# A change to a kernel

A Trainium2 kernel in raw Bass. Each change is traced through the code before it is run; then its result is given, and at the end why.

## The inputs

From the reference program:

~~~python
kernel_name = 'mk_decoder_postln_d1_seqx_r4_e0d5b6'
~~~

The reference program's inputs, by name, type and shape:

~~~text
x: float32 [2, 1024, 256]
ctx_1024: float32 [2, 77, 256]
mask_BxSxS2_ik1: int32 [2, 1024, 77]
L0_attn_Wq: float32 [256, 256]
L0_attn_Wk: float32 [256, 256]
L0_attn_Wv: float32 [256, 256]
L0_xattn_Wq: float32 [256, 256]
L0_xattn_bq: float32 [256]
L0_xattn_Wk: float32 [256, 256]
L0_xattn_bk: float32 [256]
L0_xattn_Wv: float32 [256, 256]
L0_xattn_bv: float32 [256]
L0_xattn_Wo: float32 [256, 256]
L0_xattn_bo: float32 [256]
L0_ffn_Wg: float32 [256, 8]
L0_ffn_bg: float32 [8]
L0_ffn_W1: float32 [8, 256, 512]
L0_ffn_b1: float32 [8, 512]
L0_ffn_W2: float32 [8, 512, 256]
L0_ffn_b2: float32 [8, 256]
L0_ffn_gamma: float32 [256]
L0_ffn_beta: float32 [256]
~~~

## The kernel

This version passes the check below. Parts that the changes do not touch are left out, as marked.

~~~python
from contextlib import ExitStack
import concourse.bass as bass
from concourse import mybir
ALU = mybir.AluOpType
ACT = mybir.ActivationFunctionType
AX_X = mybir.AxisListType.X
F32 = mybir.dt.float32
BF16 = mybir.dt.bfloat16
I32 = mybir.dt.int32
U32 = mybir.dt.uint32
P = 128
B, S, D = 2, 1024, 256
H, HD = 16, 16
SC = 77
NE, F = 8, 512
NT = B * S // P
C2 = D // P
TG = B * S // 512
GH = 4
# ... lines 20 to 26 left out
EPS = 1e-5
INV4 = 0.25
# ... lines 29 to 39 stand in the diff
    _s = 0
    while _s < SC:
        _r = _h * SC + _s
        _n = min(SC - _s, P - _r % P)
        V_RUNS.append((_h, _s, _n, _r // P, _r % P))
        _s += _n
MAXROW = 96
KROWS = 98
AHEAD = 8
AHEAD0 = 3
# ... lines 50 to 58 stand in the diff
HB = (2 * S + NE * (P - 1)) // P
XROWS = HB * P
FILLS = 4
XB, YB = 8, 6
XW = D + 2
RING = 4
LEAD = 6
FREE = 320
def build(nc, t):
    with ExitStack() as ctx:
        def sb(name, shape, dt=F32):
            return ctx.enter_context(nc.sbuf_tensor(name, shape, dt))
        def sem(name):
            return ctx.enter_context(nc.semaphore(name))
        bank = [ctx.enter_context(nc.psum_tensor(f"bank{i}", [P, 512], F32)) for i in range(4, 8)]
        quad = ctx.enter_context(nc.psum_tensor("quad", [P, 4, 512], F32))
        bank = [quad[:, i, :] for i in range(4)] + [b[:, :] for b in bank]
# ... lines 76 to 81 left out
        ident = sb("ident", [P, P])
# ... lines 83 to 86 left out
        before = sb("before", [P, P])
# ... lines 88 to 93 left out
        xres = sb("xres", [P, NT, D])
# ... lines 95 to 98 left out
        xrow = attn_all[:, :].bitcast(BF16).rearrange("p (n d) -> p n d", d=2 * XW)
# ... lines 100 to 124 left out
        start_of = sb("start_of", [P, 2, HB], I32)
# ... lines 126 to 132 stand in the diff
        maski = cap[:, :, :].bitcast(I32)
# ... lines 134 to 138 left out
        b1 = sb("b1", [P, NE, FC])
# ... lines 140 to 142 left out
        def sb1(name, shape, dt=F32):
            return first.enter_context(nc.sbuf_tensor(name, shape, dt))
# ... lines 145 to 160 left out
        def sbe(name, shape, dt=F32):
            return early.enter_context(nc.sbuf_tensor(name, shape, dt))
# ... lines 163 to 173 left out
        def sb2(name, shape, dt=F32):
            return second.enter_context(nc.sbuf_tensor(name, shape, dt))
        x1T = sb2("x1T", [P, C2, 512])
# ... lines 177 to 186 stand in the diff
        xb = xb32[:, :, :].bitcast(BF16)
# ... lines 188 to 193 left out
        b2 = sb("b2", [P, NE, D])
# ... lines 195 to 204 left out
        neg_hi, neg_parts, neg_turned, neg_rows = map(sem, ("neg_hi", "neg_parts", "neg_turned", "neg_rows"))
        neg_loaded = sem("neg_loaded")
        scores_ready, probs_ready, probs_used = map(sem, ("scores_ready", "probs_ready", "probs_used"))
        o_copied, o_turned, o_recip, o_normed = map(sem, ("o_copied", "o_turned", "o_recip", "o_normed"))
        out_stored = sem("out_stored")
# ... lines 210 to 222 stand in the diff
        pool_chain, xb_done = sem("pool_chain"), sem("xb_done")
        last_done = sem("last_done")
        logits_taken, constants_set, constants_done = sem("logits_taken"), sem("constants_set"), sem("constants_done")
        w_fetched = [sem("w1_fetched"), sem("w2_fetched")]
        out_done = sem("out_done")
        w_split, w_loaded_all, b2_loaded = map(sem, ("w_split", "w_loaded_all", "b2_loaded"))
# ... lines 229 to 231 left out
        chosen_done, ranks_ready, ranks_taken, row_done, start_done, tab_done = map(sem, ("chosen_done", "ranks_ready", "ranks_taken", "row_done", "start_done", "tab_done"))
# ... lines 233 to 237 left out
        yg_loaded = [sem(f"yg_loaded{i}") for i in range(HT // 2)]
        dest_done = sem("dest_done")
        mixed, normed = sem("mixed"), sem("normed")
        tile_loaded = [sem(f"tile_loaded{n}") for n in range(HT)]
        y_weighted, first_scaled, first_done = map(sem, ("y_weighted", "first_scaled", "first_done"))
# ... lines 243 to 245 left out
        START2 = (2, 3, 5)
# ... lines 247 to 254 stand in the diff
        SPREAD1 = [5 + j // 2 if j < HT else 1 + j for j in range(2 * HT)]
        JOBS = [(g, w, half) for b in range(B) for half in range(2) for g in (2 * b, 2 * b + 1) for w in (0, 1)]
        QK_JOBS, V_JOBS, EARLY_JOBS = 4 * TG, 2 * TG, 8
        QK_BANK = [(4, 5, 0, 1)[n % 4] if n < EARLY_JOBS else 7 for n in range(QK_JOBS)]
# ... lines 259 to 261 left out
        V_BANK = [6 + m % 2 for m in range(V_JOBS)]
# ... lines 263 to 274 left out
        def _(sp):
# ... lines 276 to 279 left out
            for g in range(2):
                load_input(g)
                if g == 0:
                    for i, n in enumerate(("wk", "wv")):
                        sp.dma_start(w_in[n][:, :, :], t[n + "T"].rearrange("(c p) n -> p c n", p=P)).then_inc(w_loaded[i + 1], 16)
# ... lines 285 to 291 stand in the diff
                with nc.allow_non_contiguous_dma(reason="the small bias of the experts goes over the partitions"):
                    for dst, src in late:
                        sp.dma_start(dst, src).then_inc(loaded["late_loaded"], 16)
            def store_parts(n):
# ... lines 296 to 298 left out
                for part in range(3):
# ... lines 300 to 308 left out
                    dst = scratch[name][b * 2 + half, kept, :, :].rearrange(layout, h=2, s=512)[g % 2]
# ... lines 310 to 334 left out
            load_negmax(1, 0)
# ... lines 336 to 342 stand in the diff
                if not (last and k == 3):
                    load_negmax(u + 2, k + 1)
                if job_of(u) is not None:
# ... lines 346 to 376 left out
            sp.wait_ge(s2_ready, NT)
# ... lines 378 to 384 stand in the diff
                if m == FETCHED:
                    await_outputs(sp, 0)
                    for i in range(HT // 2):
# ... lines 388 to 397 left out
        def _(pe):
            def project(n, c):
# ... lines 400 to 406 left out
                mm = pe.matmul(bank[QK_BANK[n]], w_in[("wq", "wk")[w]][:, c, half * P:half * P + P], xT[:, c, g * 512:g * 512 + 512],
# ... lines 408 to 503 left out
            def turn_x1(g):
                pe.wait_ge(x1_done, g * 4 + 4)
                if g == 0:
                    pe.wait_ge(loaded["late_loaded"], 16 * LATE)
                    pe.wait_ge(max_taken, UNITS * 16 + 2)
                elif g == 1:
                    pe.wait_ge(o_normed, UNITS + 1)
                elif g > 1:
                    pe.wait_ge(y2_done, g * 4 - 4)
                for c in range(C2):
                    for i in range(4):
                        tr = pe.transpose(bank[X1_BANK[g] + c][:, i * P:i * P + P], x1[:, i, c * P:c * P + P], ident[:, :])
                    tr.then_inc(x1_turned, 1)
            def project_q2(g, half):
                if half == 0:
                    pe.wait_ge(x1T_done, g * 2 + 2)
                for c in range(C2):
                    mm = pe.matmul(bank[Q2_BANK[g] + half], w_in["cwq"][:, c, half * P:half * P + P], x1T[:, c, :], start=(c == 0), stop=(c == C2 - 1))
                mm.then_inc(q2_ready, 1)
            def scores2(n, half):
                g, i = n // 4, n % 4
                if half == 0:
                    if i == 0:
# ... lines 527 to 534 stand in the diff
                                   kbd[rows_, g // 2, half, 2 * e:2 * e + 2, :].rearrange("p h s -> p (h s)"),
                                   start=True, stop=True, skip_group_check=True)
# ... lines 537 to 546 stand in the diff
                        pe.wait_ge(pT_done, m - 1)
                    for k, (half, c) in enumerate(chunks):
                        flat = sc2[:, n % SR, half * HALF:(half + 1) * HALF, :].rearrange("p h s -> p (h s)")
                        tr = pe.transpose(bank[4 + m % 2][0:VROWS[c], k * P:k * P + P], flat[:, c * P:c * P + VROWS[c]], ident[:, :])
                    tr.then_inc(p2_turned, 1)
                    if j:
# ... lines 553 to 573 stand in the diff
                    for c in range(C2):
                        mm = pe.matmul(bank[6 + i // 2][:, (i % 2) * D:(i % 2 + 1) * D], o2T[:, c, i * P:i * P + P], w_in["cwo"][:, c, :],
                                       start=(c == 0), stop=(c == C2 - 1))
                    mm.then_inc(y2_ready, 1)
            def turn_x2(g):
                pe.wait_ge(x2_done, g * 4 + 4)
# ... lines 580 to 585 stand in the diff
                    tr.then_inc(x2_turned, 1)
            def turn_last(c):
                if c == 0:
                    pe.wait_ge(x2_done, NT)
                    pe.wait_ge(tab_done, 1)
                    pe.wait_ge(s2_taken, NT)
                else:
                    pe.wait_ge(x2T_done, 2 * TG - 1)
                for i in range(4):
                    tr = pe.transpose(bank[3][:, i * P:i * P + P], xres[:, NT - 4 + i, c * P:c * P + P], ident[:, :])
                tr.then_inc(x2_turned, 1)
            def logits2(g):
# ... lines 598 to 600 left out
                elif g:
                    pe.wait_ge(logits_taken, g)
                for i in range(4):
                    for c in range(C2):
                        mm = pe.matmul(LOGITS[g][:, i * NE:(i + 1) * NE], x2T[:, c, i * P:(i + 1) * P], wg[:, c, :],
                                       start=(c == 0), stop=(c == C2 - 1))
                mm.then_inc(logits_ready, 1)
            def rank(g):
                h = g // 2
                pe.wait_ge(chosen_done, g + 1)
                if h:
# ... lines 612 to 617 stand in the diff
                    later = chosen[:, 4 * g + i:4 * g + i + 1, :].to_broadcast([P, HT - n, NE])
                    mm = pe.matmul(RANKS[h][:, n + 1:HT + 1, :], ones16[:, :], later, start=(n == 0), stop=True, skip_group_check=True)
                mm.then_inc(ranks_ready, 1)
# ... lines 621 to 626 left out
            def turn_out(u):
# ... lines 628 to 630 left out
                for qt in range(4):
                    tr = pe.transpose(bank[7][:, qt * P:qt * P + P], outT[:, qt * P:qt * P + P], ident[:, :])
# ... lines 633 to 694 left out
            for n in range(NT):
                g, i = n // 4, n % 4
                def next_scores(half):
# ... lines 698 to 732 stand in the diff
                    pe.wait_ge(pT_done, 3 * NT - 1 + m)
                for c in range(4):
                    tr = pe.transpose(bank[4 + m % 2].bitcast(BF16)[:, c * P:(c + 1) * P], xb[:, m % XB, c * P:(c + 1) * P], ident16[:, :])
                tr.then_inc(xb_turned, 1)
# ... lines 737 to 748 left out
            def hidden(m, at, steps):
                terms = [(half, part, c) for c in range(C2) for half, part in ((0, 0), (0, 1), (1, 0))]
                for step in steps:
                    fc, k = step // len(terms), step % len(terms)
                    half, part, c = terms[k]
                    mm = pe.matmul(bank[m % 3][:, fc * P:(fc + 1) * P], w1[half][c][fc][:, bass.ds(at, P)],
# ... lines 755 to 802 left out
        def _(dve):
# ... lines 804 to 872 left out
            def root_moments(lo, hi):
                row = [lnv[:, i, lo:hi] for i in range(8)]
                roots[0] += 1
                dve.wait_ge(root_done, roots[0])
                link(dve.tensor_tensor(row[T0], row[ROOT], row[ROOT], ALU.mult))
                link(dve.scalar_tensor_tensor(row[T0], row[T0], -0.5, row[VAR], ALU.mult, ALU.mult))
                link(dve.scalar_tensor_tensor(row[RSTD], row[T0], 1.5, row[ROOT], ALU.add, ALU.mult))
# ... lines 880 to 894 left out
            def norm_tile(out, n, src=xres):
                return dve.tensor_scalar(out, src[:, bass.ds(n, 1), :].rearrange("p o d -> p (o d)"),
                                         lnv[:, MEAN, bass.ds(n, 1)], lnv[:, RSTD, bass.ds(n, 1)], ALU.subtract, ALU.mult)
            def norm_x1(g):
# ... lines 899 to 901 left out
                for i in range(4):
# ... lines 903 to 909 stand in the diff
                dve.tensor_tensor(sc2[:, n % SR, :, :].rearrange("p (e h) s -> p e h s", e=4),
# ... lines 911 to 925 stand in the diff
                n = NT - 1
# ... lines 927 to 936 stand in the diff
                    n = 4 * g + i
                    if i < 4:
                        dve.wait_ge(y2_ready, (n | 1) + 1)
                        dve.tensor_tensor(xres[:, n, :], bank[6 + i // 2][:, (i % 2) * D:(i % 2 + 1) * D], xres[:, n, :], ALU.add).then_inc(y2_done, 1)
                    if i:
                        dve.wait_ge(y2_done, n)
                        bn = dve.bn_stats(stats[:, n - 1, :], xres[:, n - 1, :])
                return bn
            def norm_x2(g):
                for n in range(4 * g, 4 * g + 4):
                    dve.tensor_scalar(xres[:, n, :], xres[:, n, :], lnv[:, MEAN, n:n + 1], lnv[:, RSTD, n:n + 1],
                                      ALU.subtract, ALU.mult).then_inc(x2_done, 1)
            def top_two(g):
                tiles = slice(4 * g, 4 * g + 4)
# ... lines 951 to 968 left out
            def place(h):
                tiles = slice(HT * h, HT * h + HT)
                count, ends, starts = (blocks[:, i, :] for i in range(3))
                total = ranked[:, HT, :]
                dve.wait_ge(ranks_ready, 2 * h + 2)
                dve.tensor_copy(ranked[:, :, :], RANKS[h]).then_inc(ranks_taken, 1)
                dve.wait_ge(ranks_taken, h + 1)
                link(dve.tensor_tensor(fill[:, :, :], total.rearrange("p (e o) -> p e o", o=1).to_broadcast([P, NE, 8]),
                                       efull[:, :].rearrange("p (o j) -> p o j", o=1).to_broadcast([P, NE, 8]), ALU.is_gt))
                link(dve.tensor_reduce(count, fill[:, :, :], AX_X, ALU.add))
                link(dve.tensor_tensor(fill[:, :, :], upto[:, :, :], count.rearrange("p (o e) -> p o e", o=1).to_broadcast([P, NE, NE]), ALU.mult))
                link(dve.tensor_reduce(ends, fill[:, :, :], AX_X, ALU.add))
                link(dve.tensor_tensor(starts, ends, count, ALU.subtract))
                link(dve.scalar_tensor_tensor(spot[:, :, :], starts.rearrange("p (o e) -> p o e", o=1).to_broadcast([P, HT, NE]), float(P),
                                              ranked[:, 0:HT, :], ALU.mult, ALU.add))
                for j in range(2):
                    ml = dve.tensor_tensor(spots[:, j, :, :], pick[:, j, tiles, :], spot[:, :, :], ALU.mult)
                link(ml)
                link(dve.tensor_reduce(rowf[:, :, tiles], spots[:, :, :, :], AX_X, ALU.add))
                dve.tensor_copy(rowof[:, :, tiles], rowf[:, :, tiles]).then_inc(row_done, 1)
                link(dve.tensor_tensor(past[:, :, :], ends[:, 0:NE - 1].rearrange("p (o e) -> p o e", o=1).to_broadcast([P, HB, NE - 1]),
                                       iota[:, 0:HB].rearrange("p (i o) -> p i o", o=1).to_broadcast([P, HB, NE - 1]), ALU.is_le))
                link(dve.tensor_reduce(table[:, h, :], past[:, :, :], AX_X, ALU.add))
                dve.tensor_scalar(start_of[:, h, :], table[:, h, :], float(P), None, ALU.mult).then_inc(start_done, 1)
                dve.tensor_copy(tab[:, h, :], table[:, h, :]).then_inc(tab_done, 1)
                dve.tensor_tensor(gw[:, tiles, 0], top[:, tiles, 1], top[:, tiles, 0], ALU.subtract).then_inc(gap_done, 1)
            def weigh(h):
                tiles = slice(HT * h, HT * h + HT)
                dve.wait_ge(gap_exp, h + 1)
# ... lines 998 to 1007 stand in the diff
                dve.scalar_tensor_tensor(dest[:, r:r + 1], xtag[:, r, 1:2], table[:, h, i:i + 1], xtag[:, r, 0:1],
                                         ALU.not_equal, ALU.add).then_inc(dest_done, 1)
            def split_hidden(m):
# ... lines 1011 to 1013 left out
                dve.tensor_tensor(hl[:, m % 2, :, :], hid[:, m % 2, :, :], hh[:, m % 2, :, :], ALU.subtract).then_inc(hl_done, 1)
# ... lines 1015 to 1026 left out
            def mix(g, j=None):
                h = g // 2
                tiles = range(4 * g, 4 * g + 4) if j is None else range(4 * g + 2 * j, 4 * g + 2 * j + 2)
# ... lines 1030 to 1048 left out
            def unit(it, k, last):
# ... lines 1050 to 1063 left out
                elif not (last and k == 3):
                    for p in range(AHEAD):
# ... lines 1066 to 1070 left out
                        elif p == 3 and job is not None:
                            split_low(job)
                if last and k == 3:
                    dve.wait_ge(o_normed, UNITS)
                    add_attention(range(KT, KT + 4))
# ... lines 1076 to 1085 stand in the diff
                    dve.wait_ge(o_normed, 2 * KT // 2 + 1)
# ... lines 1087 to 1095 left out
            for n in range(NT):
                g, i = n // 4, n % 4
                if n == 0:
# ... lines 1099 to 1116 stand in the diff
                    start_moments(4 * g - 4, 4 * g)
                if n == 3:
                    root_moments(KT, NT)
# ... lines 1120 to 1143 stand in the diff
            start_moments(NT - 4, NT)
# ... lines 1145 to 1150 left out
            def centre(g):
                root_moments(4 * g, 4 * g + 4)
                for n in range(4 * g, 4 * g + 4):
                    ins = dve.scalar_tensor_tensor(acc[:, n, :], acc[:, n, :], lnv[:, MEAN, n:n + 1], rows["gamma"][:, :], ALU.subtract, ALU.mult)
                link(ins)
            def first_norm(g):
                dve.wait_ge(xb_done, g + 1)
                for n in range(4 * g, 4 * g + 4):
                    ins = dve.scalar_tensor_tensor(acc[:, n, :], acc[:, n, :], lnv[:, RSTD, n:n + 1], xbeta[n // HT][:, n % HT, :], ALU.mult, ALU.add)
                ins.then_inc(normed, 1)
            def last_moments(g):
                lo, hi = 4 * g, 4 * g + 4
                root_moments(lo, hi)
                dve.scalar_tensor_tensor(lnv[:, 6, lo:hi], lnv[:, MEAN, lo:hi], -1.0, lnv[:, RSTD, lo:hi], ALU.mult, ALU.mult).then_inc(mom_done, 1)
            def last_norm(g):
                root_moments(4 * g, 4 * g + 4)
                for n in range(4 * g, 4 * g + 4):
                    dve.tensor_scalar(acc[:, n, :], acc[:, n, :], lnv[:, MEAN, n:n + 1], lnv[:, RSTD, n:n + 1],
                                      ALU.subtract, ALU.mult).then_inc(last_done, 1)
            for m in range(BLOCKS):
# ... lines 1171 to 1174 left out
                if m == 0:
# ... lines 1176 to 1185 stand in the diff
                    place(1)
                elif m == 7:
# ... lines 1188 to 1203 left out
            def mix_weighted(g):
                tiles, own = slice(4 * g, 4 * g + 4), slice(4 * (g % 2), 4 * (g % 2) + 4)
# ... lines 1206 to 1236 left out
        def _(act):
# ... lines 1238 to 1286 left out
            def exp2(n):
                if n < NT - 1:
                    act.wait_ge(s2_shifted, n + 1)
                else:
                    act.wait_ge(last_shifted, 1)
# ... lines 1292 to 1307 stand in the diff
                    act.wait_ge(x1_turned, g * 2 + c + 1)
# ... lines 1309 to 1311 left out
            def keep_q2(g):
                for half in range(2):
                    act.wait_ge(q2_ready, g * 2 + half + 1)
                    if g:
                        act.wait_ge(s2_ready, g * 4)
# ... lines 1317 to 1323 stand in the diff
            def keep_x2(g):
                if g:
                    act.wait_ge(logits_ready, g)
                for c in range(C2):
                    act.wait_ge(x2_turned, 2 * g + c + 1)
                    act.activation(x2T[:, c, :], bank[X2_BANK[g] + c], ACT.Copy).then_inc(x2T_done, 1)
            def keep_high(g):
                for n in range(4 * g, 4 * g + 4):
                    act.activation(xrow[:, n, 0:D], xres[:, n, :], ACT.Copy).then_inc(xrow_done, 1)
# ... lines 1333 to 1366 left out
                unit(3, k, True)
# ... lines 1368 to 1382 stand in the diff
                act.wait_ge(xb_turned, m + 1)
# ... lines 1384 to 1400 left out
            def exp_gap(h):
                act.wait_ge(gap_done, h + 1)
                act.activation(gw[:, HT * h:HT * h + HT, 1], gw[:, HT * h:HT * h + HT, 0], ACT.Exp).then_inc(gap_exp, 1)
            def finish_tiles(g, tiles=range(4)):
                act.wait_ge(mom_done, g + 1)
# ... lines 1406 to 1416 stand in the diff
                    keep_block(m + 2)
# ... lines 1418 to 1420 left out
                elif m == 6:
# ... lines 1422 to 1442 left out
        def _(pool):
# ... lines 1444 to 1469 left out
            def step(ins):
                ins.then_inc(mask_step, 1)
                count[0] += 1
                pool.wait_ge(mask_step, count[0])
            step(pool.memset(one[:, :], 1.0))
            step(pool.memset(power[:, :], -0.5))
            step(pool.memset(vbd[:, :, :, :, :], 0.0))
            pool.memset(ones16[:, :], 1.0).then_inc(constants_done, 1)
# ... lines 1478 to 1483 stand in the diff
            for b in range(B):
                for half in range(2):
                    step(pool.tensor_tensor(kbd[:, b, half, :, :],
                                            k2T[:, half, b * SC:(b + 1) * SC].rearrange("p (o s) -> p o s", o=1).to_broadcast([P, 8, SC]),
                                            block8[:, :].rearrange("p (h o) -> p h o", o=1).to_broadcast([P, 8, SC]), ALU.mult))
            assert count[0] == MASK_STEPS
            def fill_sorted(h, i):
                lo, hi = i * HB // FILLS, (i + 1) * HB // FILLS
                pool.dma_start(xs[h].rearrange("(r p) c -> p r c", p=P)[:, lo:hi, :],
                               blank[:, :].rearrange("p (o c) -> p o c", o=1).to_broadcast([P, hi - lo, XW])).then_inc(filled[h], 16)
            WEIGHTS = ((w1raw, w1two, t["w1"].rearrange("e (c p) f -> e p c f", p=P), w1d),
                       (w2raw, w2two, t["w2"].rearrange("e (c p) f -> e p c f", p=P), w2d))
            def fetch_weights(e, k):
                raw, two, src, dst = WEIGHTS[k]
                pool.dma_start(raw[:, :].rearrange("p (c f) -> p c f", c=src.shape[2]), src[e]).then_inc(w_fetched[k], 16)
            def split_weights(e, k):
                raw, two, src, dst = WEIGHTS[k]
# ... lines 1501 to 1528 left out
            def add_bias2(n):
                pool.wait_ge(x1_done, n // 4 * 4 + 4)
                pool.tensor_tensor(xres[:, n, :], x1[:, n % 4, :], rows["cbo"][:, :], ALU.add).then_inc(x1b_done, 1)
            def scatter(n, j):
                h = n // HT
                pool.wait_ge(row_done, h + 1)
                pool.wait_ge(xlow_done, n + 1)
                pool.indirect_dma_start(xs[h], bass.IndirectOffsetOnAxis(ap=rowof[:, j, n:n + 1], axis=0), xsend[:, n, :], None).then_inc(scattered[h], 16)
            def over_heads(v):
                return v.rearrange("p (h o) -> p h o", o=1).to_broadcast([P, H, SC])
            def shift(n):
# ... lines 1540 to 1583 stand in the diff
                pool.indirect_dma_start(ys[h], bass.IndirectOffsetOnAxis(ap=dest[:, m % XB:m % XB + 1], axis=0), ysb[:, m % YB, :], None, bounds_check=2 * S - 1, oob_is_err=False).then_inc(ys_stored[m % YB], 16)
# ... lines 1585 to 1596 stand in the diff
                        pool.wait_ge(h_ready, m + 4)
                        scatter(HT + j // 2, j % 2)
# ... lines 1599 to 1606 left out
def kernel(**inputs):
# ... lines 1608 to 1614 left out
    arrays = {
# ... lines 1616 to 1618 left out
        "wg": a("L0_ffn_Wg"), "bg": a("L0_ffn_bg"), "w1": a("L0_ffn_W1"), "b1": a("L0_ffn_b1"),
        "w2": a("L0_ffn_W2"), "b2": a("L0_ffn_b2"), "gamma": a("L0_ffn_gamma"), "beta": a("L0_ffn_beta"),
        "x": x, "xT": np.ascontiguousarray(x.T),
        "wqT": np.ascontiguousarray(np.asarray(inputs["L0_attn_Wq"]).T),
        "wkT": np.ascontiguousarray(np.asarray(inputs["L0_attn_Wk"]).T),
# ... lines 1624 to 1629 stand in the diff
    }
    nc = bacc.Bacc("TRN2", target_bir_lowering=False, num_devices=1)
    t = {n: nc.dram_tensor(f"in_{n}", a.shape, mybir.dt.from_np(a.dtype), kind="ExternalInput").ap() for n, a in arrays.items()}
    t["out"] = nc.dram_tensor("out_y", (B * S, D), F32, kind="ExternalOutput").ap()
# ... lines 1634 to 1636 left out
~~~

## The check

Each version is built for the chip and then run in the instruction-level simulator with its race detector on. The run must end, and the outputs must be finite and agree with the reference within bounds. A version can fail by a data race, a semaphore race, a deadlock, NaN or inf, wrong values, a read of memory that it has not written, or a refusal by the build. The simulator fills memory that was never written with NaN and refuses most reads of bytes that still belong to an earlier tile.

## Change 1, to the kernel above

~~~diff
--- before.py
+++ after.py
@@ -29,11 +29,13 @@
 MASKED = -4.0e9
 NO_CAP = 3.0e38
 SR = 4
+PT = 3
 FAR = 3
 HALF = H // 2
 VC = -(-HALF * SC // P)
 VROWS = [min(P, HALF * SC - c * P) for c in range(VC)]
-PAIR_CHUNKS = [(2 * j * SC // P, ((2 * j + 2) * SC - 1) // P) for j in range(HALF // 2)]
+V_HEADS = [(c * P // SC, (c * P + VROWS[c] - 1) // SC + 1) for c in range(VC)]
+OW = HD + 1
 TURNS = [[(h, c) for c in range(VC - 1)] for h in range(2)] + [[(h, VC - 1) for h in range(2)]]
 V_RUNS = []
 for _h in range(HALF):
@@ -50,9 +52,9 @@
 Q_BLOCKS = ((0, 0, 3), (48, 0, 2), (80, 0, 1))
 K_BLOCKS = ((0, 0, 3), (48, 1, 2), (80, 2, 1))
 EC = 17
-MASK_STEPS = 9
+MASK_STEPS = 10
 SOON = 14
-LATE = 6
+LATE = 7
 LOADS = len(Q_BLOCKS) + len(K_BLOCKS)
 FC = F // P
 HT = NT // 2
@@ -126,7 +128,8 @@
         efull = sb("efull", [P, NE])
         upto = sb("upto", [P, NE, NE])
         kbd = sb("kbd", [P, B, 2, 8, SC])
-        vbd = sb("vbd", [P, B, 2, VC, P])
+        vbd = sb("vbd", [P, B, 2, VC, HALF * OW])
+        vone = sb("vone", [P, VC, HALF])
         xbeta = [kbd[:, :, :, :, :].rearrange("p b h e s -> p (b h e s)"), vbd[:, :, :, :, :].rearrange("p b h c q -> p (b h c q)")]
         xbeta = [v[:, 0:HT * D].rearrange("p (n d) -> p n d", d=D) for v in xbeta]
         cap = sb("cap", [P, NT, SC])
@@ -177,10 +180,10 @@
         q2T = sb2("q2T", [P, 2, 512])
         sc2 = sb2("sc2", [P, SR, H, SC])
         max2 = sb2("max2", [P, SR, H])
-        sum2 = sb2("sum2", [P, SR, H])
-        inv2 = sb2("inv2", [P, SR, H])
-        pT = sb2("pT", [P, 2, VC, 512])
+        inv2 = sb2("inv2", [P, 2, H])
+        pT = sb2("pT", [P, 2, VC, PT * P])
         o2T = sb2("o2T", [P, 2, 512])
+        o2n = sb2("o2n", [P, 4, D])
         logits = sb2("logits", [P, NT, NE])
         second.close()
         xb32 = sb("xb", [P, XB, XW])
@@ -210,13 +213,13 @@
         mask_step = sem("mask_step")
         cross_ready, k2_done, v2_done = sem("cross_ready"), sem("k2_done"), sem("v2_done")
         chain, root_wanted, root_done = map(sem, ("chain", "root_wanted", "root_done"))
-        last_shifted, last_divided = sem("last_shifted"), sem("last_divided")
+        last_shifted = sem("last_shifted")
         x1_done, x1_turned, x1T_done, x1b_done = map(sem, ("x1_done", "x1_turned", "x1T_done", "x1b_done"))
         v2_placed, v2_zeroed = sem("v2_placed"), sem("v2_zeroed")
         q2_ready, q2_done = sem("q2_ready"), sem("q2_done")
         s2_ready, s2_taken, s2_max, s2_shifted, p2_exp = map(sem, ("s2_ready", "s2_taken", "s2_max", "s2_shifted", "p2_exp"))
-        s2_summed, s2_recip, p2_done, p2_turned, pT_done = map(sem, ("s2_summed", "s2_recip", "p2_done", "p2_turned", "pT_done"))
-        o2_ready, o2T_done = sem("o2_ready"), sem("o2T_done")
+        p2_turned, pT_done = map(sem, ("p2_turned", "pT_done"))
+        o2_ready, o2_recip, o2_scaled, o2_turned, o2T_done = map(sem, ("o2_ready", "o2_recip", "o2_scaled", "o2_turned", "o2T_done"))
         y2_ready, y2_done = sem("y2_ready"), sem("y2_done")
         x2_done, x2_turned, x2T_done, xrow_done, xlow_done = map(sem, ("x2_done", "x2_turned", "x2T_done", "xrow_done", "xlow_done"))
         logits_ready, gap_done, gap_exp, stat_done, mom_done = map(sem, ("logits_ready", "gap_done", "gap_exp", "stat_done", "mom_done"))
@@ -247,8 +250,9 @@
         LOGITS = [bank[i][:, c:c + 4 * NE] for i, c in ((6, 0), (6, 0), (2, 0), (3, 0))]
         RANKS = [bank[3][:, c:c + (HT + 1) * NE].rearrange("p (n e) -> p n e", e=NE) for c in (FREE, 128)]
         Y_BANK = (6, 7)
-        SCORED = (9, 13)
-        X2_BANK = (6, 6, 0)
+        SCORED = (10, 14)
+        X2_BANK = (6, 6, 2)
+        O2 = [quad[:, half, FREE - 12:FREE - 12 + HALF * OW] for half in range(2)]
         BLOCKS = 2 * HB
         MIX = (HB + 5, HB + 12)
         FETCHED = HB + 9
@@ -285,7 +289,7 @@
                     sp.dma_start(ident[:, :], t["ident"]).then_inc(loaded["const_loaded"], 16)
             def load_late():
                 late = [(w_in[n][:, :, :], t[n].rearrange("(c p) n -> p c n", p=P)) for n in ("cwq", "cwo")]
-                late += [(before[:, :], t["before"]), (b1[:, :, :], t["b1"].rearrange("e (c p) -> p e c", p=P)),
+                late += [(vone[:, :, :], t["vone"].rearrange("p (c h) -> p c h", c=VC)), (before[:, :], t["before"]), (b1[:, :, :], t["b1"].rearrange("e (c p) -> p e c", p=P)),
                          (maski, t["mask"].rearrange("(n p) s -> p n s", p=P)),
                          (xres[:, :, :], t["x"].rearrange("(n p) d -> p n d", p=P))]
                 assert len(late) == LATE
@@ -336,7 +340,7 @@
             sp.wait_ge(v2_done, 1)
             sp.wait_ge(v2_zeroed, 1)
             for h, s0, n, c, row in V_RUNS:
-                sp.dma_start(vbd[row:row + n, :, :, c, h * HD:(h + 1) * HD].rearrange("p b h d -> p (b h) d"),
+                sp.dma_start(vbd[row:row + n, :, :, c, h * OW:h * OW + HD].rearrange("p b h d -> p (b h) d"),
                              v2[s0:s0 + n, :, :].rearrange("p b (h d) -> p (b h) d", h=2)[:, :, h * HD:(h + 1) * HD]).then_inc(v2_placed, 16)
             def sp_unit(it, k, last):
                 u = it * 4 + k
@@ -378,7 +382,7 @@
             sp.wait_ge(q2_ready, 2 * TG)
             for m in range(LEAD):
                 load_block(m)
-            sp.wait_ge(o2_ready, 2 * TG)
+            sp.wait_ge(o2_ready, NT)
             sp.dma_start(b2[:, :, :].rearrange("p e d -> p (e d)"), t["b2"].rearrange("(o e) d -> o (e d)", o=1).to_broadcast([P, NE * D])).then_inc(b2_loaded, 16)
             for m in range(LEAD, BLOCKS):
                 load_block(m)
@@ -527,8 +531,8 @@
                         pe.wait_ge(q2_done, g * 2 + 2)
                     if n:
                         pe.wait_ge(s2_taken, n)
-                    if n == NT - 2:
-                        pe.wait_ge(ranks_taken, 1)
+                    if n > FAR:
+                        pe.wait_ge(o2_scaled, n - FAR + (1 if i == 0 else 0))
                 for e in range(4):
                     rows_ = slice(2 * HD * e, 2 * HD * e + 2 * HD)
                     mm = pe.matmul(bank[e][:, 2 * SC * half:2 * SC * half + 2 * SC], q2T[rows_, half, i * P:i * P + P],
@@ -537,10 +541,7 @@
                 if half == 1:
                     mm.then_inc(s2_ready, 1)
             def turn_probs(n, between):
-                if n < NT - 2:
-                    pe.wait_ge(p2_done, n + 1)
-                else:
-                    pe.wait_ge(last_divided, n - NT + 3)
+                pe.wait_ge(p2_exp, n + 1)
                 for j, chunks in enumerate(TURNS):
                     m = 3 * n + j
                     if m >= 2:
@@ -553,21 +554,30 @@
                         between(j - 1)
                     elif n + FAR in SCORED:
                         logits2(SCORED.index(n + FAR))
-            def values2(g, half, queries=slice(0, 4 * P)):
-                if half == 0:
-                    pe.wait_ge(pT_done, 12 * g + 3 * (queries.stop // P))
-                    pe.wait_ge(q2_done, min(2 * g + 4, 2 * TG))
-                    if g:
-                        pe.wait_ge(y2_done, 4 * g)
-                        pe.wait_ge(x2T_done, min(2 * g, 2 * TG - 4))
-                        pe.wait_ge(logits_taken, min(g, 2))
-                for k in range(2):
-                    for j, chunks in enumerate(PAIR_CHUNKS):
-                        c, out_rows = chunks[k], slice(2 * HD * j, 2 * HD * j + 2 * HD)
-                        mm = pe.matmul(bank[6 + half][out_rows, queries], vbd[0:VROWS[c], g // 2, half, c, out_rows], pT[0:VROWS[c], half, c, queries],
-                                       start=(k == 0), stop=(k == 1), skip_group_check=True)
-                if queries.stop == 4 * P:
-                    mm.then_inc(o2_ready, 1)
+            def values2(n):
+                i, b = n % 4, n // 4 // 2
+                pe.wait_ge(pT_done, 3 * n + 3)
+                pe.wait_ge(s2_taken, n + FAR if i == 1 else min(n + FAR + 1, NT))
+                if n:
+                    pe.wait_ge(o2_scaled, n)
+                for half in range(2):
+                    for c in range(VC):
+                        lo, hi = (0, HALF) if c == 0 else V_HEADS[c]
+                        mm = pe.matmul(O2[half][:, lo * OW:hi * OW], pT[0:VROWS[c], half, c, n % PT * P:n % PT * P + P],
+                                       vbd[0:VROWS[c], b, half, c, lo * OW:hi * OW], start=(c == 0), stop=(c == VC - 1), skip_group_check=True)
+                mm.then_inc(o2_ready, 1)
+            def turn_o2(g, tiles=range(4)):
+                pe.wait_ge(o2_scaled, 4 * g + tiles[-1] + 1)
+                pe.wait_ge(q2_done, min(2 * g + 4, 2 * TG))
+                if g:
+                    pe.wait_ge(y2_done, 4 * g)
+                    pe.wait_ge(x2T_done, min(2 * g, 2 * TG - 4))
+                    pe.wait_ge(logits_taken, min(g, 2))
+                for half in range(2):
+                    for i in tiles:
+                        tr = pe.transpose(bank[6 + half][:, i * P:i * P + P], o2n[:, i, half * P:half * P + P], ident[:, :])
+                    if tiles[-1] == 3:
+                        tr.then_inc(o2_turned, 1)
             def project_o2(g):
                 pe.wait_ge(o2T_done, g * 2 + 2)
                 for i in range(4):
@@ -580,6 +590,7 @@
                 pe.wait_ge(q2_done, min(2 * g + 6, 2 * TG))
                 if g == TG - 2:
                     pe.wait_ge(s2_taken, NT)
+                    pe.wait_ge(ranks_taken, 1)
                 for c in range(C2):
                     for i in range(4):
                         tr = pe.transpose(bank[X2_BANK[g] + c][:, i * P:i * P + P], xres[:, 4 * g + i, c * P:c * P + P], ident[:, :])
@@ -612,6 +623,7 @@
                     pe.wait_ge(logits_taken, TG)
                 if g == 0:
                     pe.wait_ge(constants_done, 2)
+                    pe.wait_ge(s2_taken, NT)
                 for i in range(4):
                     n = 4 * (g % 2) + i
                     pe.matmul(RANKS[h][:, n, :], before16[:, :], chosen[:, 4 * g + i, :], start=(n == 0), stop=True, skip_group_check=True)
@@ -698,35 +710,30 @@
                     if n + FAR < NT:
                         scores2(n + FAR, half)
                 if i == 1 and g < TG - 1:
-                    turn_probs(n, lambda k: [project_q2(g + 1, half) for half in range(2)] if k == 0 else None)
+                    turn_probs(n, lambda k: None)
+                    values2(n)
+                    turn_x1(g + 1)
+                    for half in range(2):
+                        project_q2(g + 1, half)
                     for half in range(2):
                         next_scores(half)
-                elif i == 3 and g < TG - 1:
-                    turn_probs(n, lambda k: None)
-                else:
-                    turn_probs(n, next_scores)
-                if i == 0 and g < TG - 1:
-                    turn_x1(g + 1)
-                if i == 1 and 0 < g < TG - 1:
+                    continue
+                turn_probs(n, next_scores)
+                if i == 0 and g:
+                    turn_o2(g - 1)
+                values2(n)
+                if i == 0 and g:
+                    project_o2(g - 1)
+                if i == 2 and 0 < g < TG - 1:
                     turn_x2(g - 1)
-                if i == 3 and g < TG - 1:
-                    values2(g, 0)
-                    if n == NT - 5:
-                        pe.wait_ge(s2_taken, NT - 2)
-                        rank(0)
-                        rank(1)
-                        values2(g, 1)
-                        next_scores(0)
-                    else:
-                        next_scores(0)
-                        values2(g, 1)
-                    next_scores(1)
-                    project_o2(g)
-                elif n in (NT - 3, NT - 1):
-                    for half in range(2):
-                        values2(g, half, slice((i - 1) * P, (i + 1) * P))
-            turn_x2(TG - 2)
+                if n == NT - 4:
+                    rank(0)
+                    rank(1)
+                elif n == NT - 2:
+                    turn_x2(TG - 2)
+                    turn_o2(TG - 1, range(2))
             logits2(TG - 2)
+            turn_o2(TG - 1, range(2, 4))
             def turn_block(m):
                 pe.wait_ge(xb_loaded[m % XB], 16 * (m // XB) + 16)
                 if m < 2:
@@ -903,7 +910,7 @@
                     n = g * 4 + i
                     dve.tensor_scalar(x1[:, i, :], xres[:, n, :], lnv[:, MEAN, n:n + 1], lnv[:, RSTD, n:n + 1],
                                       ALU.subtract, ALU.mult).then_inc(x1_done, 1)
-            def take(n, between=None):
+            def take(n):
                 dve.wait_ge(s2_ready, n + 1)
                 if n >= SR:
                     dve.wait_ge(p2_turned, 3 * (n - SR) + 3)
@@ -911,15 +918,18 @@
                                   quad[:, :, 0:4 * SC].rearrange("p e (h s) -> p e h s", s=SC),
                                   cap[:, n:n + 1, :].rearrange("p o (u s) -> p o u s", u=1).to_broadcast([P, 4, 4, SC]),
                                   ALU.min).then_inc(s2_taken, 1)
-                if between is not None:
-                    between()
                 dve.wait_ge(s2_taken, n + 1)
                 dve.tensor_reduce(max2[:, n % SR, :], sc2[:, n % SR, :, :], AX_X, ALU.max).then_inc(s2_max, 1)
-            def sum_probs(n):
-                dve.wait_ge(p2_exp, n + 1)
-                dve.tensor_reduce(sum2[:, n % SR, :], sc2[:, n % SR, :, :], AX_X, ALU.add).then_inc(s2_summed, 1)
-                dve.wait_ge(s2_summed, n + 1)
-                dve.reciprocal(inv2[:, n % SR, :], sum2[:, n % SR, :]).then_inc(s2_recip, 1)
+            def scale2(n):
+                out = quad[:, 0:2, FREE - 12:FREE - 12 + HALF * OW].rearrange("p a (h d) -> p a h d", d=OW)
+                inv = inv2[:, n % 2, :].rearrange("p (a h) -> p a h", a=2)
+                dve.wait_ge(o2_ready, n + 1)
+                dve.reciprocal(inv, out[:, :, :, HD]).then_inc(o2_recip, 1)
+                dve.wait_ge(o2_recip, n + 1)
+                if n >= 4:
+                    dve.wait_ge(o2_turned, 2 * (n // 4))
+                dve.tensor_tensor(o2n[:, n % 4, :].rearrange("p (a h d) -> p a h d", a=2, d=HD), out[:, :, :, 0:HD],
+                                  inv.rearrange("p a (h o) -> p a h o", o=1).to_broadcast([P, 2, HALF, HD]), ALU.mult).then_inc(o2_scaled, 1)
             def over_heads(v):
                 return v.rearrange("p (h o) -> p h o", o=1).to_broadcast([P, H, SC])
             def last_shift():
@@ -927,10 +937,6 @@
                 dve.wait_ge(s2_max, n + 1)
                 sc = sc2[:, n % SR, :, :]
                 dve.tensor_tensor(sc, sc, over_heads(max2[:, n % SR, :]), ALU.subtract).then_inc(last_shifted, 1)
-            def last_divide(n):
-                dve.wait_ge(s2_recip, n + 1)
-                sc = sc2[:, n % SR, :, :]
-                dve.tensor_tensor(sc, sc, over_heads(inv2[:, n % SR, :]), ALU.mult).then_inc(last_divided, 1)
             def residual2(g):
                 dve.wait_ge(x1b_done, 4 * g + 4)
                 for i in range(5):
@@ -998,10 +1004,6 @@
                 link(dve.tensor_scalar(gw[:, tiles, 3], gw[:, tiles, 1], 1.0, None, ALU.add))
                 link(dve.reciprocal(gw[:, tiles, 2], gw[:, tiles, 3]))
                 link(dve.tensor_tensor(gw[:, tiles, 3], gw[:, tiles, 1], gw[:, tiles, 2], ALU.mult))
-            def low_x2(g):
-                for n in range(4 * g, 4 * g + 4):
-                    dve.wait_ge(xrow_done, n + 1)
-                    dve.tensor_tensor(xrow[:, n, D:2 * D], xres[:, n, :], xrow[:, n, 0:D], ALU.subtract).then_inc(xlow_done, 1)
             def send_rows(m):
                 h, i, r = m // HB, m % HB, m % XB
                 dve.wait_ge(xb_loaded[r], 16 * (m // XB) + 16)
@@ -1076,10 +1078,8 @@
                     dve.wait_ge(mask_step, MASK_STEPS)
                     take(0)
                     take(1)
-                    sum_probs(0)
                     take(2)
                     norm_x1(1)
-                    sum_probs(1)
                 if last and k == 2:
                     dve.wait_ge(loaded["late_loaded"], 16 * LATE)
                     dve.wait_ge(v_done, V_JOBS)
@@ -1099,18 +1099,16 @@
                     dve.wait_ge(o_normed, UNITS + 1)
                     add_attention((KT + 4, KT + 5))
                 if i == 1:
-                    if 0 < g < TG - 1:
+                    scale2(n)
+                    if g:
+                        root_moments(4 * g - 4, 4 * g)
                         norm_x2(g - 1)
-                    sum_probs(n + 1)
-                    if g == TG - 1:
-                        last_divide(n + 1)
-                    sum_probs(n + 2)
-                    if g == TG - 1:
-                        last_divide(n + 2)
-                elif i == 3 and g < TG - 1 or i == 0 and 0 < g < TG - 1:
-                    sum_probs(n + 1)
-                    if n == NT - 5:
-                        sum_probs(n + 2)
+                if n + FAR < NT:
+                    take(n + FAR)
+                if n + FAR == NT - 1:
+                    last_shift()
+                if i != 1:
+                    scale2(n)
                 if i == 0 and g:
                     bn = residual2(g - 1)
                     link(bn)
@@ -1120,24 +1118,14 @@
                     norm_x1(2)
                 if i == 3 and g == 1:
                     norm_x1(3)
-                if n == NT - 5:
-                    place(0)
                 if n + FAR in SCORED:
                     top_two(SCORED.index(n + FAR))
-                if i == 0 and 0 < g < TG - 1:
-                    take(n + FAR, lambda: root_moments(4 * g - 4, 4 * g))
-                elif n + FAR < NT:
-                    take(n + FAR)
-                if n + FAR == NT - 1:
-                    last_shift()
+                if n == NT - 4:
+                    place(0)
                 if n == 2:
                     bn = add_attention((KT + 6, KT + 7))
                     link(bn)
                     start_moments(KT, NT)
-                if i == 2 and 0 < g < TG - 1:
-                    low_x2(g - 1)
-            root_moments(NT - 8, NT - 4)
-            norm_x2(TG - 2)
             top_two(TG - 2)
             bn = residual2(TG - 1)
             link(bn)
@@ -1176,10 +1164,6 @@
                     root_moments(NT - 4, NT)
                     norm_x2(TG - 1)
                     weigh(0)
-                elif m == 1:
-                    low_x2(TG - 2)
-                elif m == 2:
-                    low_x2(TG - 1)
                 elif m == 3:
                     top_two(TG - 1)
                 elif m == 5:
@@ -1292,16 +1276,15 @@
                 act.activation(sc2[:, n % SR, :, :], sc2[:, n % SR, :, :], ACT.Exp, scale=INV4).then_inc(p2_exp, 1)
             def keep_turned(n):
                 g, i = n // 4, n % 4
-                if i == 0 and g:
-                    act.wait_ge(o2_ready, 2 * g)
+                at = slice(n % PT * P, n % PT * P + P)
+                if n >= PT:
+                    act.wait_ge(o2_ready, n - PT + 1)
                 for j, chunks in enumerate(TURNS):
-                    if j == 2 and i == 1 and g < TG - 1:
-                        keep_q2(g + 1)
                     m = 3 * n + j
                     act.wait_ge(p2_turned, m + 1)
                     (half, c), k = chunks[0], len(chunks)
                     rows_ = VROWS[c]
-                    dst = pT[0:rows_, half, c:c + k, i * P:i * P + P] if j < 2 else pT[0:rows_, :, c, i * P:i * P + P]
+                    dst = pT[0:rows_, half, c:c + k, at] if j < 2 else pT[0:rows_, :, c, at]
                     act.activation(dst, bank[4 + m % 2][0:rows_, 0:k * P].rearrange("p (k q) -> p k q", q=P), ACT.Copy).then_inc(pT_done, 1)
             def keep_x1T(g):
                 for c in range(C2):
@@ -1317,7 +1300,7 @@
                     act.activation(q2T[:, half, :], bank[Q2_BANK[g] + half], ACT.Identity, bias=cbq[:, half:half + 1]).then_inc(q2_done, 1)
             def keep_o2(g):
                 for half in range(2):
-                    act.wait_ge(o2_ready, g * 2 + half + 1)
+                    act.wait_ge(o2_turned, g * 2 + half + 1)
                     if g:
                         act.wait_ge(y2_ready, g * 4)
                     act.activation(o2T[:, half, :], bank[6 + half], ACT.Copy).then_inc(o2T_done, 1)
@@ -1368,15 +1351,14 @@
             for n in range(NT):
                 g, i = n // 4, n % 4
                 keep_turned(n)
-                if i == 0 and g < TG - 1:
+                if n + FAR - 1 < NT and n < NT - 1:
+                    exp2(n + FAR - 1)
+                if i == 0 and g:
+                    keep_o2(g - 1)
+                if i == 1 and g < TG - 1:
                     keep_x1T(g + 1)
-                if n == NT - 1:
-                    break
-                if n + FAR - 1 < NT:
-                    exp2(n + FAR - 1)
-                if i == 3:
-                    keep_o2(g)
-                if i == 1 and 0 < g < TG - 1:
+                    keep_q2(g + 1)
+                if i == 2 and g:
                     keep_x2(g - 1)
                     keep_high(g - 1)
             def keep_block(m):
@@ -1406,11 +1388,9 @@
                 for n in [4 * g + i for i in tiles]:
                     act.activation(acc[:, n, :], acc[:, n, :], ACT.Identity, bias=lnv[:, 6, n:n + 1], scale=lnv[:, 2, n:n + 1]).then_inc(out_done, 1)
             keep_o2(TG - 1)
-            keep_x2(TG - 2)
             keep_block(0)
             keep_block(1)
             exp_gap(0)
-            keep_high(TG - 2)
             for m in range(BLOCKS):
                 relu(m)
                 if m + 2 < BLOCKS:
@@ -1478,6 +1458,8 @@
             pool.memset(credit[:, 5:6], 0.0).then_inc(v2_zeroed, 1)
             pool.wait_ge(loaded["late_loaded"], 16 * LATE)
             pool.tensor_copy(before16[:, :], before[:, :]).then_inc(constants_done, 1)
+            step(pool.tensor_copy(vbd[:, :, :, :, :].rearrange("p b f c (h d) -> p (b f) c h d", d=OW)[:, :, :, :, HD],
+                                  vone[:, :, :].rearrange("p (o c) h -> p o c h", o=1).to_broadcast([P, 2 * B, VC, HALF])))
             step(pool.tensor_scalar(cap[:, :, :], maski[:, :, :], 0.0, -NO_CAP, ALU.is_equal, ALU.mult))
             step(pool.tensor_scalar(cap[:, :, :], cap[:, :, :], NO_CAP, MASKED, ALU.add, ALU.add))
             pool.wait_ge(k2_done, 1)
@@ -1540,44 +1522,33 @@
                 pool.wait_ge(s2_max, n + 1)
                 sc = sc2[:, n % SR, :, :]
                 pool.tensor_tensor(sc, sc, over_heads(max2[:, n % SR, :]), ALU.subtract).then_inc(s2_shifted, 1)
-            def divide(n):
-                pool.wait_ge(s2_recip, n + 1)
-                sc = sc2[:, n % SR, :, :]
-                pool.tensor_tensor(sc, sc, over_heads(inv2[:, n % SR, :]), ALU.mult).then_inc(p2_done, 1)
+            def low_x2(g):
+                for n in range(4 * g, 4 * g + 4):
+                    pool.wait_ge(xrow_done, n + 1)
+                    pool.tensor_tensor(xrow[:, n, D:2 * D], xres[:, n, :], xrow[:, n, 0:D], ALU.subtract).then_inc(xlow_done, 1)
             root(1, 0, KT)
             for n in range(4):
                 add_bias2(n)
             shift(0)
             shift(1)
-            divide(0)
             shift(2)
-            divide(1)
             for n in range(NT - 3):
                 g, i = n // 4, n % 4
-                if i == 1:
-                    divide(n + 1)
-                    divide(n + 2)
-                elif i == 3 or i == 0 and 0 < g < TG - 1:
-                    divide(n + 1)
-                if n == NT - 5:
-                    divide(n + 2)
-                    for j in range(2):
-                        scatter(0, j)
-                elif n == NT - 4:
-                    for j in range(2):
-                        scatter(1, j)
+                if n + FAR < NT - 1:
+                    shift(n + FAR)
                 if i == 0 and g:
                     root(2 + g, 4 * g - 4, 4 * g)
-                if n + FAR < NT - 1:
-                    shift(n + FAR)
                 if i in (1, 2) and g < TG - 1:
                     add_bias2(4 * g + 2 + 2 * i)
                     add_bias2(4 * g + 3 + 2 * i)
                 if n == 2:
                     root(2, KT, NT)
-            for k in range(2, HT):
+                if i == 3 and g:
+                    low_x2(g - 1)
+            for k in range(HT):
                 for j in range(2):
                     scatter(k, j)
+            low_x2(TG - 2)
             def send_block(m):
                 h = m // HB
                 pool.wait_ge(y_done, m + 1)
@@ -1585,12 +1556,14 @@
             def add_beta(g):
                 pool.wait_ge(x2_done, 4 * g + 4)
                 pool.wait_ge(s2_ready, NT)
-                pool.wait_ge(o2_ready, 2 * TG)
+                pool.wait_ge(o2_ready, NT)
                 own = slice(4 * (g % 2), 4 * (g % 2) + 4)
                 pool.tensor_tensor(xbeta[g // 2][:, own, :], xres[:, 4 * g:4 * g + 4, :],
                                    rows["beta"][:, :].rearrange("p (o d) -> p o d", o=1).to_broadcast([P, 4, D]), ALU.add).then_inc(xb_done, 1)
             root(6, NT - 4, NT)
             for m in range(BLOCKS):
+                if m == 1:
+                    low_x2(TG - 1)
                 send_block(m)
                 for j, at in enumerate(SPREAD1):
                     if at == m:
@@ -1624,6 +1597,7 @@
         "wvT": np.ascontiguousarray(np.asarray(inputs["L0_attn_Wv"]).T),
         "ident": np.eye(P, dtype=np.float32),
         "block8": np.repeat(np.eye(8, dtype=np.float32), HD, axis=0),
+        "vone": np.stack([(np.arange(c * P, c * P + P)[:, None] // SC == np.arange(HALF)[None, :]) for c in range(VC)], 1).reshape(P, VC * HALF).astype(np.float32),
         "iota": np.tile(np.arange(HB, dtype=np.float32), (P, 1)),
         "slots": np.arange(NT * P, dtype=np.float32).reshape(NT, P).T % S * 2,
         "before": np.triu(np.ones((P, P), np.float32), 1),
~~~

### Trace

1. Hunks in order.
- Constants: `PT = 3`, `V_HEADS`, `OW = 17`, MASK_STEPS 9→10, LATE 6→7.
- Buffers: `vbd` [2,2,5,136], new `vone` [5,8], `inv2` two slots, `pT` three tile slots, new `o2n` [4,256], `sum2` gone.
- Semaphores: `last_divided`, `s2_summed`, `s2_recip`, `p2_done` gone; `o2_recip`, `o2_scaled`, `o2_turned` new.
- `SCORED` (10,14), `X2_BANK` (6,6,2), `O2` in banks 0 and 1.
- Sync: `vone` load, vbd placement, `o2_ready` wait NT.
- PE: `scores2` wait, `turn_probs`, `values2`, `turn_o2`, `turn_x2`, `rank`, loop order.
- DVE: `scale2` replaces the divides, `low_x2` leaves, loop order.
- ACT: `keep_turned`, `keep_o2`, loop order.
- Pool: `vone` copy, `low_x2`, no divide, later scatters.
- Host: array `vone`.

2. Counts. `late` holds cwq, cwo, vone, before, b1, maski, xres, which is 7. Steps: 3 memsets, the vone copy, 2 for cap, 4 for kbd, which is 10. Both asserts hold.

3. Does the chunk arithmetic cover every head? HALF*SC is 616, VC is 5 and VROWS is 128 four times, then 104. V_HEADS gives (0,2), (1,4), (3,5), (4,7), (6,8). Chunk 0 uses lo=0, hi=8 with start=True, so all 136 columns get written bits; chunks 1 to 4 add on their own heads. The columns a chunk skips have zero weights there. Host `vone` has row c*128+p, head (row // 77); rows from 616 give head 8 and stay zero. The column of ones therefore sums exactly that head's 77 exponentials.

4. Do the operands fit? `O2` covers columns 308 to 444 of one bank, and scores cover 0 to 308. The Trainium skill's page on PSUM says a start clears bits over the whole bank, not data. Scores are all start and stop, and the five matmuls of a half follow one another, so no open group loses its bits. `scale2` has one PSUM tensor input, as that page requires. The Pool copy touches SBUF only.

5. Who orders the ones before the first read? Pool copies `vone` after `late_loaded`, as a step. DVE does `wait_ge(mask_step, MASK_STEPS)` before `take(0)`, and `values2(0)` waits `s2_taken` 4. The V DMAs go to `h * OW:h * OW + HD`, never column 16, after `v2_zeroed`. The wait on `v2_placed` is in left-out lines; it stood neither in the old `values2` nor in the printed `scores2`, so it was not removed here.

6. Banks 0 and 1: can PE write while DVE reads? The PSUM page makes that an error per bank and quadrant.
- n=0: scores 3 are issued, then `values2(0)` waits s2_taken 4, so take(3) has ended. `scale2(0)` waits o2_ready 1.
- n=1: `values2(1)` waits s2_taken 4 and o2_scaled 1, then scores2(4) waits o2_scaled 4-3+1=2. DVE runs scale2(1) before take(4), matching.
- n=2: scores2(5) waits o2_scaled 2; then values2(2) waits s2_taken 6. DVE takes 5, then scales 2.
- n=13: the i==1 wait is 16, all taken. n=15: min(19,16)=16 and o2_scaled 15.

After the loop `turn_o2(TG - 1, range(2, 4))` waits o2_scaled 16 ahead of the hidden layer's use of bank 0.

7. Slots. `keep_turned(3)` overwrites pT slot 0 after o2_ready 1. `inv2` slot n%2 is rewritten after o2_ready n+1, which followed o2_scaled n. `scale2(4)` rewrites o2n slot 0 after o2_turned 2; PE issues `turn_o2(0)` before `values2(4)`, so this cannot cycle. `scale2(12)` needs 6, and `turn_o2(2)` precedes values2(12).

8. Banks 6 and 7. At n=4: turn_o2(0), keep_o2(0), project_o2(0), then residual2(0) gives y2_done 4. At n=5 `turn_x1(2)` waits y2_done 4. At n=6 `turn_x2(0)` waits x2_done 4, made by norm_x2(0) at n=5, and q2_done 6. At n=7 comes logits2(0), then top_two(0). At n=8 `turn_o2(1)` waits q2_done 6, y2_done 4, x2T_done 2 and logits_taken 1. At n=12 the values are 8, 8, 4, 2. At n=14 the half turn waits o2_scaled 14, y2_done 12, x2T_done 4, logits_taken 2. X1_BANK and Q2_BANK are left out; the waits that guard them remain.

9. Bank 3. rank(0) and rank(1) run at n=12; rank(0) waits s2_taken 16, and chosen_done 2 comes from top_two(1) at n=11. place(0) reads on DVE at n=12. The later `turn_x2(2)` writes banks 2 and 3 at n=14 after `ranks_taken` 1 and s2_taken NT. `logits2(2)` goes to bank 2; its x2T wait lies in left-out lines, as for the other groups. The last turns to bank 3 come later on PE.

10. Is there a cycle around n=12? PE: turn_probs(12) with scores 15, turn_o2(2), values2(12), project_o2(2), ranks. ACT: keep_turned(12), exp2(14), keep_o2(2). exp2(14) needs shift(14), which Pool issues at n=11 before `low_x2(1)`; that needs take(14) from DVE n=11. DVE: take(15), last_shift, scale2(12), residual2(2), place(0). Each awaits only earlier work. ACT n=13 runs exp2(15) on `last_shifted` 1.

11. At n=14, ACT `keep_x2(2)` stands before keep_turned(15). PE issues turn_x2(2) in its n=14, needing x2_done 12 from DVE n=13, whose root_moments(8,12) needs Pool's root(5) at n=12. Root order on Pool is 1, 2 (n=2), 3, 4, 5, 6; DVE's calls fall before the loop, then at n=3, 5, 9, 13 and m=0. They agree.

12. Pool `low_x2`: n=7 needs xrow_done 4 (ACT n=6), n=11 needs 8 (ACT n=10). Scatters 0 to 7 need row_done 1 and xlow_done up to 8, both available. low_x2(2) needs 12 (ACT n=14). low_x2(3) at m=1 precedes the half-one scatters at m=5. The ACT line of keep_high(3) is left out; Pool may wait there while ysb has six slots.

13. Space and overlays. In the second region pT shrinks by 5120, sum2 and inv2 by 384, and o2n adds 4096: net minus 1408. vbd and vone add 800 outside it. The total cannot be formed.
Could a later buffer reach o2T or o2n, now at about 43648 to 51840, too early? xb needs 8256 bytes, over x1T, q2T and the first bytes of sc2; loads of its slots 0 to 5 follow s2_ready and q2_ready, the rest o2_ready NT. b2's offset follows left-out buffers. This one stays open, though the printed buffers give no overlap.

14. `xbeta` takes 2048 of vbd's 2720 elements, and `add_beta` waits `o2_ready` NT, past the last read of vbd.

15. The riskiest new access is `scale2` reading banks 0 and 1 between score writes; `pe.wait_ge(o2_scaled, n - FAR + (1 if i == 0 else 0))` together with the `s2_taken` wait in `values2` closes it. No printed line gives a fault; the remaining risk is the overlay of step 13. The forecast is a pass.

Verdict before the run: it passes the check (chance of passing: 77 in 100).

### Result

The version failed with a data race.

~~~text
RaceCondition: Single-core race (core 0)
WRITE(b2) without proper synchronization with prior op READ(inv2) which is DVE instruction #628, but this WRITE is only synchronized with DVE instructions through #626. The current op is SDMA packets on HWDGE queue of SP (qSPDynamicHW) engines 0,1,2,3,4,5,6,7,8,9,10,11,12,13,14,15 (#178 on engine 0).
Prior Instruction I-10128 : DVE TensorTensor wait:S[o2_turned]>=6 out=[dt.float32@o2n_set+768:[[1024, 128], [1, 256]]] in=[dt.float32@quad_set+308:[[2048, 128], [512, 2], [17, 8], [1, 16]], dt.float32@inv2_set+16:[[32, 128], [1, 16], [0, 16]]] op=AluOpType.mult  update:S[o2_scaled]++1
Current Instruction I-342 :  SP DMACopy wait:S[o2_ready]>=16 out=[dt.float32@b2_set:[[2048, 128], [1, 2048]]] in=[dt.float32@in_b2_set:[[0, 128], [1, 2048]]] queue=qSPDynamicHW mode=Copy oob_is_err=True cce_op=AluOpType.bypass single_packet=False ant_dge_precooked=True  update:S[b2_loaded]+=16
~~~

## Trying a fix

The message has the DMA that writes `b2` (SP, waiting `o2_ready` 16) unordered after DVE #628, whose read of `inv2` at +16 is slot 1; its `o2_turned` wait of 6 fits `scale2(15)`. DVE is covered only through #626. `b2` is allocated after `second.close()`, so it likely shares `inv2`'s bytes. `values2(15)` raises `o2_ready` to 16, and only then does `scale2(15)` run its reciprocal and multiply. The division used to precede the value matmuls; the change put it behind them, but set the load's wait to `sp.wait_ge(o2_ready, NT)`. The load needs the end of the last multiply: `o2_scaled` 16, which also implies `o2_ready` 16. Waiting at the load leaves the buffers alone. The other such wait, in `add_beta`, guards `vbd`, which `scale2` does not touch, so it stands.

~~~diff
--- before.py
+++ after.py
@@ -383,5 +383,5 @@
             for m in range(LEAD):
                 load_block(m)
-            sp.wait_ge(o2_ready, NT)
+            sp.wait_ge(o2_scaled, NT)
             sp.dma_start(b2[:, :, :].rearrange("p e d -> p (e d)"), t["b2"].rearrange("(o e) d -> o (e d)", o=1).to_broadcast([P, NE * D])).then_inc(b2_loaded, 16)
             for m in range(LEAD, BLOCKS):
~~~

DVE raises `o2_scaled` to 16 with the multiply that reads `inv2` last, after its own wait on all sixteen value groups, so reads of `pT` and `inv2` both precede the load. From `inv2` at byte 28160, the 8192 bytes of `b2` cannot reach `o2T` at 43648. `scale2(15)` needs no load behind this wait, so no cycle arises, and space is unchanged. What remains is a second overlay or bank fault in left-out lines; a pass is more likely. Chance of passing: 77 in 100.

The patched version passed the check.

The run confirms the cure: `o2_scaled` 16 comes from the multiply that reads `inv2` last, and the check passed, though not on a chip. No other order was needed. The patch keeps the whole change and gives up only the overlap of the `b2` load, and of the SP loads behind it, with the last tile's scaling. That `b2` shares the bytes of `inv2` was said as likely, from left-out lines; the message bears it out. No other printed wait shows the slip.

## Why change 1 failed

A load into reused bytes has to be ordered after the last access to those bytes, and a semaphore stands for that only if it is incremented at or after that access. One value of `o2_ready` releases both `dve.wait_ge(o2_ready, n + 1)` and the SP load, so nothing orders the two.

In the passing kernel the divide read `inv2`, then came `p2_done` or `last_divided`, the transposes, the matmuls and only then `o2_ready`.

The Trainium skill's page "Trainium Architecture — The Big Picture" calls unsynced concurrent access to the same memory a real hazard, so a run on the chip could give wrong results: wrong scales in the last tile, or a `b2` overwritten by the reciprocal. How often is not run.

The trace in hindsight. Step 13 is where it went wrong. It asked whether a later buffer could reach "o2T or o2n" too early, noted "o2_ready NT" only for the later loads of xb and left b2's offset open, and never asked the same of `inv2`. It assumed that `o2_ready` still means the end of the second region's use. Its close, "the printed buffers give no overlap", is false: `b2` and `inv2` are both printed buffers, and the message shows that they share bytes. Step 7 had the needed fact in hand: `inv2` is rewritten after o2_ready n+1 (and read after that), so with n=15 after 16, the very value on which SP starts.

The printed SP hunk merely changes `2 * TG` to `NT`. The exact offset of `b2` is not printed, but a wait on the attention before a load of constants signals reused bytes.

The offsets of step 13 recount correctly, and they put `inv2` at 28160 to 28288 from `x1T`. Step 15 then named bank reads in `scale2` as the riskiest access and missed its SBUF operand; its "No printed line gives a fault" passed over the printed SP wait, the one line that the patched version changes. The other steps' counts checked here stand.

To carry over. When a change moves a consumer to the far side of a semaphore, revisit every other wait on that semaphore that releases reused memory: list each old buffer whose bytes are reused and check that its last access precedes the increment, or is ordered before the new write in some other way.
